# A change to a kernel

A Trainium2 kernel in raw Bass. Each change is traced through the code before it is run; then its result is given, and at the end why.

## The inputs

From the reference program:

~~~python
kernel_name = 'mk_macaron_d1_jaxref_r8_1b28fb'
~~~

The reference program's inputs, by name, type and shape:

~~~text
L0_attn_x: float32 [4, 512, 128]
L0_attn_in_proj_w: float32 [772, 128]
L0_attn_conv_w: float32 [512, 4]
L0_attn_conv_b: float32 [512]
L0_attn_dt_bias: float32 [4]
L0_attn_A_log: float32 [4]
L0_attn_D: float32 [4]
L0_attn_norm_w: float32 [256]
L0_attn_out_proj_w: float32 [128, 256]
L0_attn_ln_w: float32 [128]
L0_attn_ln_b: float32 [128]
L0_ffn_Wr: float32 [128, 8]
L0_ffn_br: float32 [8]
L0_ffn_W1: float32 [8, 128, 512]
L0_ffn_b1: float32 [8, 512]
L0_ffn_W2: float32 [8, 512, 128]
L0_ffn_b2: float32 [8, 128]
~~~

## The kernel

This version passes the check below. Parts that the changes do not touch are left out, as marked.

~~~python
import concourse.bass as bass
from concourse import mybir
from contextlib import ExitStack
F32 = mybir.dt.float32
BF16 = mybir.dt.bfloat16
I32 = mybir.dt.int32
U32 = mybir.dt.uint32
ALU = mybir.AluOpType
ACT = mybir.ActivationFunctionType
AX = mybir.AxisListType
ds = bass.ds
P = 128
BATCH, SEQ, D = 4, 512, 128
TOK = BATCH * SEQ
NT = TOK // P
NC = SEQ // P
NE, HID, KTOP = 8, 512, 2
HC = HID // P
NG = KTOP * NT
SLOT_TILES = NG + NE - 1
TRIO = 3
LAP = 2 * TRIO
TURNS = SLOT_TILES // LAP
assert LAP > SLOT_TILES - TURNS * LAP > 0
W1W = HID + HC
INNER, STATE, HEADS, HD, TAPS = 256, 128, 4, 64, 4
CONV = INNER + 2 * STATE
IC = INNER // P
VECS = NE * HC + CONV // P + IC
EPS = 1e-5
LEAST_DECAY = -100.0
RSQRT_SEED = float(0x5F3759DF)
Z0, DT0, X0 = 0, INNER, INNER + HEADS
WCOLS = 2 * INNER + 2 * STATE + HEADS
class Steps:
    def __init__(self, engine, sem):
        self.engine, self.sem, self.base, self.n, self.fixed = engine, sem, 0, 0, 0
    def done(self, instruction):
        instruction.then_inc(self.sem, 1)
        self.n += 1
    def settle(self):
        self.engine.wait_ge(self.sem, self.base + self.n)
    def link(self, instruction):
        self.done(instruction)
        self.settle()
    def enter(self, i, per):
        self.fixed = self.base + self.n
        self.base, self.n, self.per = self.fixed + i * per, 0, per
    def leave(self, count):
        assert self.n == self.per, (self.n, self.per)
        self.base, self.n = self.fixed + count * self.per, 0
BLOCKS = (2, 3, 0, 1, 4, 5)
def early(turn, u):
    return isinstance(turn, int) and turn * LAP + u < TRIO
def beyond(i, n):
    return not (isinstance(i, int) and i < n)
def in_steps(engine, ahead):
    def step(turn, u):
        for k in sorted(ahead, reverse=True):
            t, w = turn + (u + k) // LAP, (u + k) % LAP
            if not (isinstance(t, int) and t * LAP + w >= SLOT_TILES):
                ahead[k](t, w)
    for early_step in range(-max(ahead), 0):
        for k in sorted(ahead, reverse=True):
            if early_step + k >= 0:
                ahead[k](0, early_step + k)
# ... lines 67 to 73 left out
def tiles_of(u):
    return len(range(u, SLOT_TILES, LAP))
def row(tensor, t):
    return tensor[:, ds(t, 1), :].rearrange("p a c -> p (a c)")
def macaron_block(nc, x, in_proj_w, conv_w, conv_b, dt_bias, A_log, D_skip, norm_w, out_proj_w,
                  ln_w, ln_b, Wr, br, W1, b1, W2, b2, out):
    ctx = ExitStack()
    with ctx:
        def sb(name, shape, dt=F32):
            return ctx.enter_context(nc.sbuf_tensor(name, shape, dt))
        def sem(name):
            return ctx.enter_context(nc.semaphore(name))
        X = sb("X", [P, NT, D])
        XN = sb("XN", [P, NT, D])
        XNT = sb("XNT", [P, TOK])
# ... lines 89 to 96 left out
        WT = sb("WT", [P, WCOLS])
        out_rows = sb("out_rows", [P, INNER])
        WoT = sb("WoT", [P, IC, D])
        cw = sb("cw", [P, TAPS, TAPS])
# ... lines 101 to 108 left out
        lnb = sb("lnb", [P, D])
        ident = sb("ident", [P, P])
        ones = sb("ones", [P, P])
        upto = sb("upto", [P, P])
        after = sb("after", [P, P])
        before_bf = sb("before_bf", [P, P], BF16)
# ... lines 115 to 167 left out
        XG = [sb(f"XG{u}", [P, D]) for u in range(LAP)]
        XT = [sb(f"XT{u}", [P, P]) for u in range(TRIO)]
        W1B = [sb(f"W1B{u}", [P, W1W]) for u in range(TRIO)]
        H = [sb(f"H{u}", [P, HC, P]) for u in range(TRIO)]
        YS = [sb(f"YS{u}", [P, D]) for u in range(LAP)]
# ... lines 173 to 175 left out
        sp = [sb(f"sp{k}", [P, NT, HEADS]) for k in range(5)]
        dt = sb("dt", [P, NT, HEADS])
        la = sb("la", [P, NT, HEADS])
        decay = sb("decay", [P, 3, NT, HEADS])
        dtd = sb("dtd", [P, NT, HEADS])
        acc = [sb(f"acc{k}", [P, SEQ]) for k in range(TAPS)]
        conv = [sb(f"conv{k}", [P, SEQ]) for k in range(TAPS)]
        gz = Y12
        xdt = [sb(f"xdt{u}", [P, INNER]) for u in range(2)]
        xend = [sb(f"xend{u}", [P, INNER]) for u in range(2)]
        btok = [sb(f"btok{u}", [P, STATE]) for u in range(2)]
        gm = [sb(f"gm{u}", [P, P]) for u in range(2)]
        seg_rhs = [sb(f"seg_rhs{u}", [P, HEADS, P]) for u in range(2)]
        eseg = [sb(f"eseg{u}", [P, HEADS, P]) for u in range(2)]
        mix = [sb(f"mix{u}", [P, HEADS, P]) for u in range(2)]
        spare = sb("spare", [P, 1])
        S = sb("S", [P, INNER])
        S_kept = sb("S_kept", [P, INNER])
        yi = sb("yi", [P, INNER])
        yt = [sb(f"yt{u}", [P, INNER]) for u in range(2)]
        y2T = sb("y2T", [P, NC, IC, P])
        sq = [sb(f"sq{u}", [P, IC, P]) for u in range(2)]
        O = sb("O", [P, NT, D + 1])
        res, fin = Y1, Y2
        PS = [ctx.enter_context(nc.psum_tensor(f"PS{i}", [P, 512], F32)) for i in range(8)]
        xn_dram = nc.dram_tensor("xn_rows", [TOK, D], F32, kind="Internal").ap()
        y_dram = nc.dram_tensor("y_rows", [KTOP * TOK + SLOT_TILES * P, D], F32, kind="Internal").ap()
# ... lines 203 to 261 left out
        s_es = sem("s_es")
        s_xd = sem("s_xd")
        s_xe = sem("s_xe")
        s_gmm = sem("s_gmm")
        s_mix = sem("s_mix")
        s_yp = sem("s_yp")
        s_u = sem("s_u")
        s_S = sem("s_S")
        s_kept = sem("s_kept")
        s_yt = sem("s_yt")
        s_yT = sem("s_yT")
        s_y2 = sem("s_y2")
        s_sq = sem("s_sq")
        s_sqs = sem("s_sqs")
# ... lines 276 to 281 left out
        N_CONST = 10
        QUARTER = NG // 4
        EARLIER = NT - NC
        N_PARAMS = 12 + 2 * IC
        WR, PARAMS, WEIGHTS = 16 * 2, 16 * N_PARAMS, 16 * 3
        def wait_xn(engine, n, g):
            if g == 1:
                engine.wait_ge(s_xn[1], NC * (n + 1))
            else:
                engine.wait_ge(s_xn[0], NC * ((BATCH - 1) * n + max(g, 1)))
        @block.sync
        def _(sp_):
            for g in range(BATCH):
                sp_.dma_start(X[:, g * NC:(g + 1) * NC, :], xf[:, g * NC:(g + 1) * NC, :]).then_inc(s_x[g], 16)
            sp_.dma_start(WrS[:], Wr).then_inc(s_wr, 16)
            sp_.dma_start(BrS[:], br.partition_broadcast(P)).then_inc(s_wr, 16)
            params = [
                (vec_rows[0:NE * HC, :], b1.rearrange("e (c p) -> (e c) p", p=P)),
                (in_rows[:, 0:2, :], in_proj_w[0:INNER, :].rearrange("(c p) d -> p c d", p=P)),
                (in_rows[:, 2:6, :], in_proj_w[INNER:INNER + CONV, :].rearrange("(c p) d -> p c d", p=P)),
                (in_rows_dt[:], in_proj_w[INNER + CONV:INNER + CONV + HEADS, :]),
                (out_rows[:], out_proj_w),
                (cw[:], conv_w.rearrange("(c p) k -> p c k", p=P)),
                (vec_rows[NE * HC:NE * HC + TAPS, :], conv_b.rearrange("(c p) -> c p", p=P)),
                (vec_rows[NE * HC + TAPS:VECS, :], norm_w.rearrange("(c p) -> c p", p=P)),
                (dtb[:], dt_bias.partition_broadcast(P)), (alog[:], A_log.partition_broadcast(P)),
                (lnw[:], ln_w.partition_broadcast(P)), (lnb[:], ln_b.partition_broadcast(P)),
            ]
            params += [(Dch[k * HD:(k + 1) * HD, c:c + 1], D_skip[2 * c + k:2 * c + k + 1].partition_broadcast(HD))
                       for c in range(IC) for k in range(2)]
            assert len(params) == N_PARAMS
            for dst, src in params:
                sp_.dma_start(dst, src).then_inc(s_par, 16)
            for dst, src in (
                (W1S[:, :, 0:HID], W1.rearrange("e d h -> d e h")),
                (W2S[:].rearrange("p e c d -> p (e c) d"), W2.rearrange("e (c p) d -> p (e c) d", p=P)),
                (B2S[:], b2.partition_broadcast(P)),
            ):
                sp_.dma_start(dst, src).then_inc(s_w, 16)
            xn_v = xn_dram.rearrange("(t p) d -> p t d", p=P)
            y_v = y_dram[0:KTOP * TOK, :].rearrange("(k t p) d -> k p t d", p=P, k=KTOP)
            for layer in range(2):
                for g in range(BATCH):
                    wait_xn(sp_, 2 * layer, g)
                    sp_.dma_start(xn_v[:, g * NC:(g + 1) * NC, :], XN[:, g * NC:(g + 1) * NC, :]).then_inc(s_xnd, 16)
                for u in range(LAP):
                    sp_.wait_ge(s_sc[u], 16 * tiles_of(u) * (layer + 1))
                for g in (0, BATCH - 1, *range(1, BATCH - 1)):
                    for k, Y in enumerate((Y1, Y2)):
                        sp_.dma_start(Y[:, g * NC:(g + 1) * NC, :], y_v[k, :, g * NC:(g + 1) * NC, :]).then_inc(s_yl[g], 16)
            for g in range(BATCH):
                if g < BATCH - 1:
                    sp_.wait_ge(s_comb, 2 + g + 1)
                else:
                    sp_.wait_ge(s_comb_pool, 2)
                sp_.dma_start(of[:, g * NC:(g + 1) * NC, :], X[:, g * NC:(g + 1) * NC, :]).then_inc(s_out, 16)
            sp_.wait_ge(s_out, 16 * BATCH)
        def heads(ap):
            return ap.rearrange("p (h d) -> p h d", h=HEADS)
        def by_chunk(k, q):
            return (decay[:, k, ds(q, 1), :].rearrange("p a h -> p (a h)").unsqueeze(2)
                    .broadcast_to([P, HEADS, HD]))
        @block.gpsimd
        def _(pool):
            g = nc.gpsimd
            st = Steps(pool, s_pool)
            st.done(g.memset(ident[:], 0.0))
            st.done(g.memset(ones[:], 1.0))
            st.done(g.memset(upto[:], 1.0))
            st.done(g.memset(after[:], 1.0))
            st.done(g.memset(before_bf[:], 1.0))
            st.done(g.memset(ones_bf[:], 1.0))
            st.settle()
            g.affine_select(out=ident[:], in_=ident[:], compare_op=ALU.not_equal, fill=1.0, base=0,
                            pattern=[[-1, P]], channel_multiplier=1).then_inc(s_const, 1)
            g.affine_select(out=upto[:], in_=upto[:], compare_op=ALU.is_ge, fill=0.0, base=0,
                            pattern=[[1, P]], channel_multiplier=-1).then_inc(s_const, 1)
            g.affine_select(out=after[:], in_=after[:], compare_op=ALU.is_gt, fill=0.0, base=0,
                            pattern=[[-1, P]], channel_multiplier=1).then_inc(s_const, 1)
            g.affine_select(out=before_bf[:], in_=before_bf[:], compare_op=ALU.is_gt, fill=0.0, base=0,
                            pattern=[[1, P]], channel_multiplier=-1).then_inc(s_const, 1)
            small = dict(allow_small_or_imprecise_dtypes=True)
            g.iota(iota_e[:], pattern=[[1, NE]], base=0, channel_multiplier=0, **small).then_inc(s_const, 1)
            g.iota(iota_t[:], pattern=[[P, NT]], base=0, channel_multiplier=0, **small).then_inc(s_const, 1)
            g.iota(iota_st[:], pattern=[[1, SLOT_TILES]], base=0, channel_multiplier=0, **small).then_inc(s_const, 1)
            g.iota(iota_p[:], pattern=[[0, 1]], base=0, channel_multiplier=1, **small).then_inc(s_const, 1)
            g.iota(slot_id[:], pattern=[[P, SLOT_TILES]], base=0, channel_multiplier=1, **small).then_inc(s_const, 1)
            g.iota(group_val[:], pattern=[[1, NG]], base=-NG, channel_multiplier=0, **small).then_inc(s_const, 1)
            g.iota(iota_a[:], pattern=[[1, SLOT_TILES], [0, NG]], base=0, channel_multiplier=0, **small).then_inc(s_iota, 1)
            g.iota(iota_b[:], pattern=[[1, P], [0, NG]], base=0, channel_multiplier=0, **small).then_inc(s_iota, 1)
            def experts(layer):
                pool.wait_ge(s_xnd, 16 * BATCH * (layer + 1))
                pool.wait_ge(s_rows, layer + 1)
                def gather(j):
                    u = j % LAP
                    if j >= LAP:
                        pool.wait_ge(s_xt, layer * SLOT_TILES + j - LAP + 1)
                    g.indirect_dma_start(out=XG[u][:], out_offset=None, in_=xn_dram,
                                         in_offset=bass.IndirectOffsetOnAxis(ap=rows_in[:, j:j + 1], axis=0)
                                         ).then_inc(s_gath[u], 16)
                def scatter(j):
                    u = j % LAP
                    pool.wait_ge(s_yc, layer * SLOT_TILES + j + 1)
                    g.indirect_dma_start(out=y_dram, in_=YS[u][:], in_offset=None,
                                         out_offset=bass.IndirectOffsetOnAxis(ap=rows_out[:, j:j + 1], axis=0)
                                         ).then_inc(s_sc[u], 16)
# ... lines 388 to 399 left out
            def mixer():
                def segments(q, u):
                    if beyond(q, 2):
                        pool.wait_ge(s_seg, q - 1)
                    g.tensor_tensor(seg_rhs[u][:], upto[:].unsqueeze(1).broadcast_to([P, HEADS, P]),
                                    row(la, q).unsqueeze(2).broadcast_to([P, HEADS, P]), ALU.mult).then_inc(s_segr, 1)
                def mixing(q, u):
                    pool.wait_ge(s_gmm, q + 1)
                    pool.wait_ge(s_es, q + 1)
                    if beyond(q, 2):
                        pool.wait_ge(s_yp, q - 1)
                    g.tensor_tensor(mix[u][:], eseg[u][:], gm[u][:].unsqueeze(1).broadcast_to([P, HEADS, P]),
                                    ALU.mult).then_inc(s_mix, 1)
                def squares(q, u):
                    pool.wait_ge(s_sq, q + 1)
                    g.tensor_tensor(sq[u][:, 0, :], sq[u][:, 0, :], sq[u][:, 1, :], ALU.add).then_inc(s_sqs, 1)
# ... lines 416 to 424 left out
                def batch(b, last_batch=False):
                    for c in range(NC):
                        q = b * NC + c
                        u = c % 2
                        if not (last_batch and c >= NC - 2):
                            segments(q + 2, u)
                        if beyond(q, 3):
                            squares(q - 3, 1 - u)
                        mixing(q, u)
                        if 0 < c < NC - 1:
                            pool.wait_ge(s_S, b * (NC - 1) + c)
                            g.tensor_tensor(heads(S_kept[:]), heads(S[:]), by_chunk(2, q), ALU.mult).then_inc(s_kept, 1)
                batch(0)
                with pool.Fori(1, BATCH - 1) as b:
                    batch(b)
                batch(BATCH - 1, True)
                for q in range(NT - 3, NT):
                    squares(q, q % 2)
            experts(0)
            mixer()
            experts(1)
        @block.tensor
        def _(pe):
            mm = nc.tensor.matmul
            def keep_busy(n):
                for _ in range(n):
                    mm(PS[0][:, 0:P], ident[:], ones[:], start=True, stop=True)
            def norm_project(n, rhs, width, besides=None):
                def small(g):
                    bank = PS[1 if g == BATCH - 1 and not besides else 2]
                    pe.wait_ge(s_xnt, BATCH * n + g + 1)
                    for t in range(g * NC, (g + 1) * NC):
                        last = mm(bank[:, t * width:(t + 1) * width], XNT[:, t * P:(t + 1) * P], rhs,
                                  start=True, stop=True)
                    if g == BATCH - 1 or (g == BATCH - 2 and not besides):
                        last.then_inc(s_small, 1)
                if n:
                    pe.wait_ge(s_near, n)
                    keep_busy(26 if n == 1 else 20)
                for groups in ((0, 1), (2, 3)) if besides else ((0, 1), (2,), (3,)):
                    for k in groups:
                        wait_xn(pe, n, k)
                        for c in range(NC):
                            last = nc.tensor.transpose(PS[3 + k][:, c * P:(c + 1) * P], XN[:, k * NC + c, :], ident[:])
                        last.then_inc(s_lnT, 1)
                    if besides and 0 in groups:
# ... lines 471 to 475 left out
            def weights():
                pe.wait_ge(s_par, PARAMS)
                for c in range(4):
                    nc.tensor.transpose(PS[6][:, c * P:(c + 1) * P], in_rows[:, c, :], ident[:])
                for c in range(2):
                    nc.tensor.transpose(PS[7][:, c * P:(c + 1) * P], in_rows[:, 4 + c, :], ident[:])
                nc.tensor.transpose(PS[7][:, 256:256 + HEADS], in_rows_dt[:], ident[0:HEADS, 0:HEADS])
                nc.tensor.transpose(PS[7][:, 260:260 + VECS], vec_rows[:], ident[0:VECS, 0:VECS])
                for c in range(IC):
                    last = nc.tensor.transpose(PS[5][:, c * P:(c + 1) * P], out_rows[:, c * P:(c + 1) * P], ident[:])
                last.then_inc(s_prep, 1)
            def experts(layer):
                pe.wait_ge(s_picks, layer + 1)
                mm(PS[3][:, 0:NT * NE], before_bf[:], picks_bf[:], start=True, stop=True)
                mm(PS[4][:, 0:NT * NE], ones_bf[:], picks_bf[:], start=True, stop=True).then_inc(s_cnt, 1)
                pe.wait_ge(s_w1s, 1)
                pe.wait_ge(s_ids, 2 * (layer + 1))
                for q in range(NG):
                    if q % QUARTER == 0:
                        pe.wait_ge(s_ob, 4 * layer + q // QUARTER + 1)
                    last = mm(PS[5][:, 0:2 * SLOT_TILES], onehot_b[:, :, q], rhs_ids[:, :, :, q],
                              start=(q == 0), stop=(q == NG - 1))
                last.then_inc(s_idp, 1)
# ... lines 499 to 501 left out
                def turned(turn, u):
                    j = turn * LAP + u
                    pe.wait_ge(s_gath[u], 16 * (layer * tiles_of(u) + turn + 1))
                    if not (early(turn, u) and u == 0):
                        pe.wait_ge(s_xtc, B0 + j)
                    nc.tensor.transpose(PS[0][:, 0:P], XG[u][:], ident[:]).then_inc(s_xt, 1)
                def up(turn, u):
                    j = turn * LAP + u
                    w = u % TRIO
                    pe.wait_ge(s_xtc, B0 + j + 1)
                    pe.wait_ge(s_w1, B0 + j + 1)
                    for half, ready in enumerate((s_upa, s_upb)):
                        for c in range(2):
                            h = 2 * half + c
                            last = mm(PS[2 + TRIO * half + w][:, c * P:(c + 1) * P], W1B[w][:, h * P:(h + 1) * P],
                                      XT[w][:], start=True, stop=True)
                        last.then_inc(ready, 1)
                def down(turn, u):
                    j = turn * LAP + u
                    w = u % TRIO
                    e = pe.value_load(te_i[0:1, ds(j, 1)], min_val=0, max_val=NE - 1)
                    pe.wait_ge(s_ra, B0 + j + 1)
                    pe.wait_ge(s_rb, B0 + j + 1)
                    if not (early(turn, u) and u == 0):
                        pe.wait_ge(s_yc, B0 + j)
                    for c in range(HC):
                        last = mm(PS[1][:, 0:D], H[w][:, c, :], W2S[:, ds(e, 1), c, :].rearrange("p a d -> p (a d)"),
                                  start=(c == 0), stop=(c == HC - 1))
                    last.then_inc(s_y, 1)
                in_steps(pe, {2: turned, 1: up, 0: down})
            def mixer():
                def project(n, m):
                    k = BLOCKS[m]
                    if m == 0 and not beyond(n, 1):
                        pe.wait_ge(s_xnt, BATCH + 1)
                    if m >= 2:
                        pe.wait_ge(s_cv, n * TAPS + (m - 1))
                    elif beyond(n, 1):
                        pe.wait_ge(s_silu, n * 6 - 1 + m)
                    w0 = X0 + k * P if k < TAPS else Z0 + (k - TAPS) * P
                    mm(PS[m % 2][:], WT[:, w0:w0 + P], XNT[:, ds(n * SEQ, SEQ)], start=True,
                       stop=True).then_inc(s_proj, 1)
                def segments(q, u):
                    pe.wait_ge(s_segr, q + 1)
                    if beyond(q, 1):
                        pe.wait_ge(s_es, q)
                    mm(PS[5][:], after[:], seg_rhs[u][:].rearrange("p h t -> p (h t)"), start=True,
                       stop=True).then_inc(s_seg, 1)
                def batch(b, last_batch=False):
                    first = isinstance(b, int) and b == 0
                    def s1(c):
                        q = b * NC + c
                        tile = slice(c * P, (c + 1) * P)
                        if c == 0:
                            pe.wait_ge(s_silu, b * 6 + TAPS)
                        if c:
                            pe.wait_ge(s_xe, b * (NC - 1) + c)
                        elif not first:
                            pe.wait_ge(s_xd, q)
                        for i in range(IC):
                            nc.tensor.transpose(PS[2][:, i * P:(i + 1) * P], conv[i][:, tile], ident[:])
                        mm(PS[2][:, 2 * P:3 * P], conv[2][:, tile], conv[3][:, tile], start=True,
                           stop=True).then_inc(s_tr, 1)
                        if c < NC - 1:
                            if not (first and c == 0):
                                pe.wait_ge(s_bt, b * (NC - 1) + c)
                            if not first and c == 0:
                                pe.wait_ge(s_oc, q - 2)
                            if not first and c == 2:
                                pe.wait_ge(s_oc, q - 3)
                            nc.tensor.transpose(PS[4][:, 2 * P:3 * P], conv[2][:, tile], ident[:]).then_inc(s_trb, 1)
                    def s2(c):
                        q = b * NC + c
                        tile = slice(c * P, (c + 1) * P)
                        u = c % 2
                        if not (first and c == 0):
                            pe.wait_ge(s_yt, q)
                        for i in range(IC):
                            mm(PS[6][:, i * P:(i + 1) * P], conv[i][:, tile], diagD[:, i, :], start=(i == 0),
                               stop=False, skip_group_check=True)
                        pe.wait_ge(s_mix, q + 1)
                        pe.wait_ge(s_xd, q + 1)
                        for h in range(HEADS):
                            last = mm(PS[6][:, h * HD:(h + 1) * HD], mix[u][:, h, :], xdt[u][:, h * HD:(h + 1) * HD],
                                      start=False, stop=True, skip_group_check=True)
                        if c:
                            pe.wait_ge(s_S, b * (NC - 1) + c)
                            last = mm(PS[6][:, INNER:2 * INNER], conv[3][:, tile], S[:], start=True, stop=True,
                                      skip_group_check=True)
                        last.then_inc(s_yp, 1)
                        if c < NC - 1:
                            pe.wait_ge(s_bt, b * (NC - 1) + c + 1)
                            pe.wait_ge(s_xe, b * (NC - 1) + c + 1)
                            if not (first and c == 0):
                                pe.wait_ge(s_S, b * (NC - 1) + c)
                            mm(PS[3][:, 0:INNER], btok[u][:], xend[u][:], start=True, stop=True).then_inc(s_u, 1)
                    def s3(c):
                        q = b * NC + c
                        pe.wait_ge(s_yt, q + 1)
                        if not (first and c == 0):
                            pe.wait_ge(s_y2, q)
                        for i in range(IC):
                            last = nc.tensor.transpose(PS[7][:, i * P:(i + 1) * P], yt[c % 2][:, i * P:(i + 1) * P], ident[:])
                        last.then_inc(s_yT, 1)
                    if first:
                        pe.wait_ge(s_la, 1)
                        flat = la[:].rearrange("p t h -> p (t h)")
                        for k, m in enumerate((upto, after, ones)):
                            last = mm(PS[3][:, k * NT * HEADS:(k + 1) * NT * HEADS], m[:], flat, start=True, stop=True)
                        last.then_inc(s_dec, 1)
                    s1(0)
                    if first:
                        segments(0, 0)
                    if not last_batch:
                        project(b + 1, 0)
                    if first:
                        segments(1, 1)
                        pe.wait_ge(s_dece, 1)
                    for c in range(NC):
                        if c + 1 < NC:
                            s1(c + 1)
                        if c == NC - 1 and not last_batch:
                            segments(b * NC + c + 2, c % 2)
                        s2(c)
                        if not last_batch:
                            project(b + 1, c + 1)
                        if c < (NC - 2 if last_batch else NC - 1):
                            segments(b * NC + c + 2, c % 2)
                        if c:
                            s3(c - 1)
                        if not (first and c < 2):
                            pe.wait_ge(s_bt, b * (NC - 1) + min(c + 2, NC - 1))
                            project_out(b * NC + c - 2, (c - 2) % NC)
                    if not last_batch:
                        project(b + 1, TAPS + 1)
                    s3(NC - 1)
                def project_out(q, c):
                    pe.wait_ge(s_y2, q + 1)
                    if beyond(q, 1):
                        pe.wait_ge(s_oc, q)
                    for i in range(IC):
                        mm(PS[4][:, 0:D], y2T[:, c, i, :], WoT[:, i, :], start=(i == 0), stop=(i == IC - 1))
                    pe.wait_ge(s_sqs, q + 1)
                    mm(PS[4][:, D:D + 1], sq[c % 2][:, 0, :], ones[:, 0:1], start=True, stop=True).then_inc(s_o, 1)
                norm_project(1, WT[:, DT0:DT0 + HEADS], HEADS, lambda m: project(0, m))
                for m in range(2, TAPS + 2):
                    project(0, m)
                batch(0)
                with pe.Fori(1, BATCH - 1) as b:
                    batch(b)
                batch(BATCH - 1, True)
                project_out(NT - 2, NC - 2)
                project_out(NT - 1, NC - 1)
# ... lines 655 to 664 left out
        def _(act):
            A = nc.scalar.activation
            st = Steps(act, s_act)
            def norm(n, g):
                act.wait_ge(s_rs, n + 1)
                if n == 1:
                    act.wait_ge(s_xnd, 16 * BATCH)
                for t in range(g * NC, (g + 1) * NC):
                    A(XN[:, t, :], X[:, t, :], ACT.Identity, bias=shift[:, t:t + 1],
                      scale=rs[:, t:t + 1]).then_inc(s_xn[1], 1)
            def norm_project(n, besides=None):
                norm(n, 1)
                for g in range(BATCH):
                    act.wait_ge(s_lnT, BATCH * n + g + 1)
                    A(XNT[:, g * SEQ:(g + 1) * SEQ], PS[3 + g][:], ACT.Copy).then_inc(s_xnt, 1)
                    if g == 1 and besides:
                        besides(0)
                        besides(1)
            def weights():
                act.wait_ge(s_prep, 1)
                act.wait_ge(s_par, PARAMS)
                st.done(A(WT[:, Z0:Z0 + INNER], PS[6][:, 0:INNER], ACT.Copy))
                st.done(A(WT[:, X0:X0 + INNER], PS[6][:, INNER:2 * INNER], ACT.Copy))
                st.done(A(WT[:, X0 + INNER:X0 + CONV], PS[7][:, 0:2 * P], ACT.Copy))
                st.done(A(WT[:, DT0:DT0 + HEADS], PS[7][:, 256:256 + HEADS], ACT.Copy))
                st.done(A(W1S[:, :, HID:W1W], PS[7][:, 260:260 + NE * HC].rearrange("p (e c) -> p e c", e=NE), ACT.Copy))
# ... lines 691 to 704 left out
                def weights_of(turn, u):
                    j = turn * LAP + u
                    w = u % TRIO
                    e = act.value_load(te_i[0:1, ds(j, 1)], min_val=0, max_val=NE - 1)
                    if not early(turn, u):
                        act.wait_ge(s_upb, B0 + j - TRIO + 1)
                        act.wait_ge(s_ra, B0 + j - TRIO + 1)
                        act.wait_ge(s_rb, B0 + j - TRIO + 1)
                    A(W1B[w][:], W1S[:, ds(e, 1), :].rearrange("p a h -> p (a h)"), ACT.Copy).then_inc(s_w1, 1)
                def relu(turn, u):
                    j = turn * LAP + u
                    w = u % TRIO
                    act.wait_ge(s_upb, B0 + j + 1)
                    act.wait_ge(s_w1, B0 + j + 1)
                    if not early(turn, u):
                        act.wait_ge(s_y, B0 + j - TRIO + 1)
                    for c in range(2):
                        last = A(H[w][:, 2 + c, :], PS[2 + TRIO + w][:, c * P:(c + 1) * P], ACT.Relu,
                                 bias=W1B[w][:, HID + 2 + c:HID + 3 + c])
                    last.then_inc(s_rb, 1)
# ... lines 725 to 732 left out
            def mixer():
                def tap(n, m):
                    k = BLOCKS[m]
                    act.wait_ge(s_proj, n * 6 + (m + 1))
                    if beyond(n, 1):
                        act.wait_ge(s_silu, n * 6 - 6 + (m + 1))
                    A(acc[m][:], PS[m % 2][:], ACT.Identity, bias=cb[:, k:k + 1],
                      scale=cw[:, k, TAPS - 1:TAPS]).then_inc(s_tap, 1)
                def silu(n, m):
                    if m < TAPS:
                        act.wait_ge(s_cv, n * TAPS + (m + 1))
                        if beyond(n, 1):
                            act.wait_ge(s_yp, n * NC)
                        A(conv[BLOCKS[m]][:], acc[m][:], ACT.Silu).then_inc(s_silu, 1)
                    else:
                        act.wait_ge(s_proj, n * 6 + (m + 1))
                        A(gz[:, m - TAPS, ds(n * NC, NC), :].rearrange("p c t -> p (c t)"), PS[m % 2][:], ACT.Silu).then_inc(s_silu, 1)
                def decays(q, u):
                    act.wait_ge(s_seg, q + 1)
                    if beyond(q, 2):
                        act.wait_ge(s_mix, q - 1)
                    A(eseg[u][:].rearrange("p h t -> p (h t)"), PS[5][:], ACT.Exp).then_inc(s_es, 1)
                def copy_out(q):
                    act.wait_ge(s_o, q + 1)
                    A(row(O, q), PS[4][:, 0:D + 1], ACT.Copy).then_inc(s_oc, 1)
                def load_table(function):
                    A(spare[:], ones[:, 0:1], function).then_inc(s_table, 1)
                def batch(b, last_batch=False):
                    first = isinstance(b, int) and b == 0
                    def copy_b(c):
                        act.wait_ge(s_trb, b * (NC - 1) + (c + 1))
                        if c >= 2:
                            act.wait_ge(s_u, b * (NC - 1) + (c - 1))
                        elif not first:
                            act.wait_ge(s_u, b * (NC - 1))
                        A(btok[c % 2][:], PS[4][:, 2 * P:3 * P], ACT.Copy).then_inc(s_bt, 1)
                    def squares(c):
                        q = b * NC + c
                        act.wait_ge(s_y2, q + 1)
                        if not (first and c < 2):
                            act.wait_ge(s_o, q - 1)
                        A(sq[c % 2][:], y2T[:, c, :, :], ACT.Square).then_inc(s_sq, 1)
                    copy_b(0)
                    if first:
                        act.wait_ge(s_dec, 1)
                        A(decay[:].rearrange("p k t h -> p (k t h)"), PS[3][:, 0:3 * NT * HEADS],
# ... lines 779 to 781 left out
                    for c in range(NC):
                        if c + 1 < NC - 1:
                            copy_b(c + 1)
                        if not last_batch:
                            tap(b + 1, c)
                            if c == 0 and not first:
                                load_table(ACT.Exp)
                        if not (last_batch and c >= NC - 2):
# ... lines 790 to 795 left out
                        if c and c < NC - 1:
                            squares(c - 1)
                        if not (first and c < 2):
                            copy_out(b * NC + c - 2)
                    if not last_batch:
# ... lines 801 to 814 left out
                with act.Fori(1, BATCH - 1) as b:
                    batch(b)
                batch(BATCH - 1, True)
                copy_out(NT - 2)
                copy_out(NT - 1)
# ... lines 820 to 826 left out
        def _(dve):
# ... lines 828 to 832 left out
                def link(instruction):
                    nonlocal k
                    st.done(instruction)
                    if besides:
                        besides(k)
                        k += 1
                    st.settle()
# ... lines 840 to 844 left out
            def in_turn(action, tiles):
                return lambda k: action(tiles[k]) if k < len(tiles) else None
            def statistics(src, t):
                side.done(v.bn_stats(stats[:, t, :], src[:, t, :]))
            def scales(lo, hi, besides=None):
                side.settle()
                for t in range(lo, hi):
                    st.done(v.bn_aggr(mv[:, t, :], stats[:, t, :]))
                st.settle()
                st.link(v.tensor_scalar(rv[:, lo:hi], mv[:, lo:hi, 1], EPS, None, ALU.add))
                rsqrt(rs[:, lo:hi], rv[:, lo:hi], rt[:, lo:hi], besides)
            def norm(n, head, prepare):
                def apply(t):
                    v.tensor_scalar(XN[:, t, :], X[:, t, :], mv[:, t, 0:1], rs[:, t:t + 1],
                                    ALU.subtract, ALU.mult).then_inc(s_xn[0], 1)
# ... lines 860 to 869 left out
            def parameters():
                dve.wait_ge(s_par, PARAMS)
                dve.wait_ge(s_w1s, 1)
                for c in range(IC):
                    st.done(v.tensor_scalar(diagD[:, c, :], ident[:], Dch[:, c:c + 1], None, ALU.mult))
                st.settle()
            def route(layer):
# ... lines 877 to 924 left out
                def by_group(ap, n):
                    return ap[:].unsqueeze(1).broadcast_to([P, n, NG])
# ... lines 927 to 953 left out
                def copy_xt(turn, u):
                    j = turn * LAP + u
                    w = u % TRIO
                    dve.wait_ge(s_xt, B0 + j + 1)
                    if not early(turn, u):
                        dve.wait_ge(s_upb, B0 + j - TRIO + 1)
                    v.tensor_copy(XT[w][:], PS[0][:, 0:P]).then_inc(s_xtc, 1)
                def relu(turn, u):
                    j = turn * LAP + u
                    w = u % TRIO
                    dve.wait_ge(s_upa, B0 + j + 1)
                    dve.wait_ge(s_w1, B0 + j + 1)
                    for c in range(2):
                        last = v.tensor_scalar(H[w][:, c, :], PS[2 + w][:, c * P:(c + 1) * P],
                                               W1B[w][:, HID + c:HID + c + 1], 0.0, ALU.add, ALU.max)
                    last.then_inc(s_ra, 1)
                def add_bias(turn, u):
                    j = turn * LAP + u
                    e = dve.value_load(te_i[0:1, ds(j, 1)], min_val=0, max_val=NE - 1)
                    dve.wait_ge(s_y, B0 + j + 1)
                    if beyond(turn, 1):
                        dve.wait_ge(s_sc[u], 16 * (layer * tiles_of(u) + turn))
                    v.tensor_tensor(YS[u][:], PS[1][:, 0:D], row(B2S, e), ALU.add).then_inc(s_yc, 1)
                in_steps(dve, {2: copy_xt, 1: relu, 0: add_bias})
            def combine(layer, g):
                first_choice(layer, g)
                side.settle()
                for t in range(g * NC, (g + 1) * NC):
                    last = add_choice(1, Y2, t)
                last.then_inc(s_comb, 1)
            def add_choice(k, Y, t):
                return v.scalar_tensor_tensor(out=X[:, t, :], in0=Y[:, t, :], scalar=gate[:, k, t:t + 1],
                                              in1=X[:, t, :], op0=ALU.mult, op1=ALU.add)
            def first_choice(layer, g):
                dve.wait_ge(s_yl[g], 32 * (layer + 1))
                for t in range(g * NC, (g + 1) * NC):
                    side.done(add_choice(0, Y1, t))
            def time_steps(besides):
                def link(instruction):
                    st.done(instruction)
                    besides()
                    st.settle()
# ... lines 996 to 1010 left out
                st.link(v.tensor_scalar(z, dtr[:], 0.0, None, ALU.max))
                st.link(v.scalar_tensor_tensor(out=dt[:], in0=p, scalar=2.0, in1=z, op0=ALU.mult, op1=ALU.add))
                dve.wait_ge(s_w1s, 1)
                st.link(v.tensor_tensor(la[:], dt[:], expA[:].unsqueeze(1).broadcast_to([P, NT, HEADS]), ALU.mult))
                v.tensor_scalar(la[:], la[:], -1.0, LEAST_DECAY, ALU.mult, ALU.max).then_inc(s_la, 1)
                dve.wait_ge(s_dece, 1)
                st.link(v.tensor_tensor(dtd[:], dt[:], decay[:, 1, :, :], ALU.mult))
            def rms(lo, hi, besides=None):
                dve.wait_ge(s_oc, hi)
                st.link(v.tensor_scalar(rv[:, lo:hi], O[:, lo:hi, D], 1.0 / INNER, EPS, ALU.mult, ALU.add))
                rsqrt(rs[:, lo:hi], rv[:, lo:hi], rt[:, lo:hi], besides)
            def residual(lo, hi):
                for t in range(lo, hi):
                    side.done(v.scalar_tensor_tensor(out=res[:, t, :], in0=O[:, t, 0:D], scalar=rs[:, t:t + 1],
                                                     in1=XN[:, t, :], op0=ALU.mult, op1=ALU.add))
            def weigh(t):
                side.done(v.scalar_tensor_tensor(out=fin[:, t, :], in0=res[:, t, :], scalar=mv[:, t, 0:1], in1=lnw[:],
                                                 op0=ALU.subtract, op1=ALU.mult))
            def add_normed(t):
                side.done(v.scalar_tensor_tensor(out=X[:, t, :], in0=fin[:, t, :], scalar=rs[:, t:t + 1], in1=X[:, t, :],
                                                 op0=ALU.mult, op1=ALU.add))
            def finish_earlier(c):
                if c == 0:
                    rms(0, EARLIER - NC)
                elif c == 1:
                    residual(0, EARLIER - NC)
                elif c == 2:
                    rms(EARLIER - NC, EARLIER)
                    residual(EARLIER - NC, EARLIER)
                else:
                    side.settle()
                    for t in range(EARLIER):
                        statistics(res, t)
            def finish():
# ... lines 1045 to 1051 left out
                    add_normed(t)
                residual(EARLIER, NT)
                side.settle()
                for t in range(NT):
                    statistics(res if t >= EARLIER else X, t)
                side.settle()
                dve.sem_inc(s_near, 1)
                for t in range(NT):
                    st.done(v.bn_aggr(mv[:, t, :], stats[:, t, :]))
                st.settle()
                st.link(v.tensor_scalar(rv[:], mv[:, :, 1], EPS, None, ALU.add))
                rsqrt(rs[:], rv[:], rt[:], in_turn(weigh, range(EARLIER, NT)))
            def finish_last():
                side.settle()
                for t in range(EARLIER, NT):
                    add_normed(t)
                side.settle()
                for t in range(EARLIER, NT):
                    statistics(X, t)
            def mixer():
                def by_head(tensor, q):
                    return row(tensor, q).unsqueeze(2).broadcast_to([P, HEADS, HD])
                def tap(n, m, j):
                    back = TAPS - 1 - j
                    if j == 0:
                        dve.wait_ge(s_tap, n * TAPS + (m + 1))
                    else:
                        side.settle()
                    last = v.scalar_tensor_tensor(out=acc[m][:, back:SEQ], in0=PS[m % 2][:, 0:SEQ - back],
                                                  scalar=cw[:, BLOCKS[m], j:j + 1], in1=acc[m][:, back:SEQ],
                                                  op0=ALU.mult, op1=ALU.add)
                    if j < TAPS - 2:
                        side.done(last)
                    else:
                        last.then_inc(s_cv, 1)
                def taps(n, m):
                    for j in range(TAPS - 1):
                        tap(n, m, j)
                def batch(b, last_batch=False):
                    first = isinstance(b, int) and b == 0
                    def d1(c):
                        q = b * NC + c
                        u = c % 2
                        dve.wait_ge(s_tr, q + 1)
                        if not (first and c < 2):
                            dve.wait_ge(s_mix, q - 1)
                        v.tensor_tensor(gm[u][:], PS[2][:, INNER:INNER + P], upto[:], ALU.mult).then_inc(s_gmm, 1)
                        if not (first and c < 2):
                            dve.wait_ge(s_yp, q - 1)
                        v.tensor_tensor(heads(xdt[u][:]), heads(PS[2][:, 0:INNER]), by_head(dt, q),
                                        ALU.mult).then_inc(s_xd, 1)
                        if c < NC - 1:
                            if c >= 2:
                                dve.wait_ge(s_u, b * (NC - 1) + (c - 1))
                            elif not first:
                                dve.wait_ge(s_u, b * (NC - 1))
                            v.tensor_tensor(heads(xend[u][:]), heads(PS[2][:, 0:INNER]), by_head(dtd, q),
                                            ALU.mult).then_inc(s_xe, 1)
                    def d2(c, between):
                        q = b * NC + c
                        u = c % 2
                        between(0)
                        dve.wait_ge(s_yp, q + 1)
                        if c:
                            st.done(v.tensor_tensor(heads(yi[:]), heads(PS[6][:, INNER:2 * INNER]), by_chunk(0, q),
                                                    ALU.mult))
                        between(1)
                        if c < NC - 1:
                            dve.wait_ge(s_u, b * (NC - 1) + (c + 1))
                            if c:
                                dve.wait_ge(s_kept, b * (NC - 2) + c)
                                v.tensor_tensor(S[:], S_kept[:], PS[3][:, 0:INNER], ALU.add).then_inc(s_S, 1)
                            else:
                                v.tensor_copy(S[:], PS[3][:, 0:INNER]).then_inc(s_S, 1)
                        if not (first and c < 2):
                            dve.wait_ge(s_yT, q - 1)
                        if c:
                            st.settle()
                            v.tensor_tensor(yt[u][:], yi[:], PS[6][:, 0:INNER], ALU.add).then_inc(s_yt, 1)
                        else:
                            v.tensor_copy(yt[u][:], PS[6][:, 0:INNER]).then_inc(s_yt, 1)
                        between(2)
                    def d3(c):
                        q = b * NC + c
                        dve.wait_ge(s_yT, q + 1)
                        if c == 0:
                            dve.wait_ge(s_silu, (b + 1) * 6)
                        if not first:
                            dve.wait_ge(s_o, q - NC + 1)
                        v.tensor_tensor(y2T[:, c, :, :], PS[7][:, 0:INNER].rearrange("p (i t) -> p i t", i=IC),
                                        gz[:, :, ds(q, 1), :].rearrange("p i a t -> p i (a t)"), ALU.mult).then_inc(s_y2, 1)
                    d1(0)
                    for c in range(NC):
                        if c + 1 < NC:
                            d1(c + 1)
                        if c == NC - 1 and not last_batch:
                            taps(b + 1, c)
                        d2(c, (lambda k: None) if last_batch or c == NC - 1 else (lambda k: tap(b + 1, c, k)))
                        if c and c < NC - 1:
                            d3(c - 1)
                        if last_batch:
                            finish_earlier(c)
                    d3(NC - 2)
                    d3(NC - 1)
                for m in range(2):
                    taps(0, m)
                rest = [(m, j) for m in (2, 3) for j in range(TAPS - 1)]
                time_steps(lambda: tap(0, *rest.pop(0)) if rest else None)
                assert not rest
                before, before_side = st.n, side.n
                batch(0)
                steps, side_steps = st.n - before, side.n - before_side
                with dve.Fori(1, BATCH - 1) as b:
                    st.enter(b - 1, steps)
                    side.enter(b - 1, side_steps)
                    batch(b)
                    st.leave(BATCH - 2)
                    side.leave(BATCH - 2)
                batch(BATCH - 1, True)
            def on_arrival(t):
                if t % NC == 0:
                    dve.wait_ge(s_x[t // NC], 16)
                statistics(X, t)
            def first_choice_of_2(k):
                if k == 0:
                    dve.wait_ge(s_yl[2], 32)
                if k < NC:
                    side.done(add_choice(0, Y1, 2 * NC + k))
            def second_half_of_x():
                side.settle()
                for t in range(2 * NC, 3 * NC):
                    st.done(add_choice(1, Y2, t))
                st.settle()
                dve.wait_ge(s_comb_pool, 1)
                for t in range(2 * NC, NT):
                    statistics(X, t)
# ... lines 1188 to 1211 left out
_INS = ["L0_attn_x", "L0_attn_in_proj_w", "L0_attn_conv_w", "L0_attn_conv_b", "L0_attn_dt_bias", "L0_attn_A_log",
        "L0_attn_D", "L0_attn_norm_w", "L0_attn_out_proj_w", "L0_attn_ln_w", "L0_attn_ln_b", "L0_ffn_Wr", "L0_ffn_br",
        "L0_ffn_W1", "L0_ffn_b1", "L0_ffn_W2", "L0_ffn_b2"]
def kernel(**inputs):
# ... lines 1216 to 1221 left out
    for name in _INS:
        a = _np.ascontiguousarray(inputs[name])
        arrays[f"in_{name}"] = a
        args.append(nc.dram_tensor(f"in_{name}", a.shape, _mybir.dt.from_np(a.dtype), kind="ExternalInput").ap())
    out = nc.dram_tensor("out_x", (BATCH, SEQ, D), F32, kind="ExternalOutput").ap()
# ... lines 1227 to 1230 left out
~~~

## The check

Each version is built for the chip and then run in the instruction-level simulator with its race detector on. The run must end, and the outputs must be finite and agree with the reference within bounds. A version can fail by a data race, a semaphore race, a deadlock, NaN or inf, wrong values, a read of memory that it has not written, or a refusal by the build. The simulator fills memory that was never written with NaN and refuses most reads of bytes that still belong to an earlier tile.

## Change 1, to the kernel above

~~~diff
--- before.py
+++ after.py
@@ -554,13 +554,17 @@
                         tile = slice(c * P, (c + 1) * P)
                         if c == 0:
                             pe.wait_ge(s_silu, b * 6 + TAPS)
-                        if c:
-                            pe.wait_ge(s_xe, b * (NC - 1) + c)
+                        if c >= 2:
+                            pe.wait_ge(s_xe, b * (NC - 1) + (c - 1))
                         elif not first:
-                            pe.wait_ge(s_xd, q)
+                            if c:
+                                pe.wait_ge(s_xd, q - 1)
+                            else:
+                                pe.wait_ge(s_xe, b * (NC - 1))
+                        bank = PS[2 + c % 2]
                         for i in range(IC):
-                            nc.tensor.transpose(PS[2][:, i * P:(i + 1) * P], conv[i][:, tile], ident[:])
-                        mm(PS[2][:, 2 * P:3 * P], conv[2][:, tile], conv[3][:, tile], start=True,
+                            nc.tensor.transpose(bank[:, i * P:(i + 1) * P], conv[i][:, tile], ident[:])
+                        mm(bank[:, INNER:INNER + P], conv[2][:, tile], conv[3][:, tile], start=True,
                            stop=True).then_inc(s_tr, 1)
                         if c < NC - 1:
                             if not (first and c == 0):
@@ -594,12 +598,18 @@
                             pe.wait_ge(s_xe, b * (NC - 1) + c + 1)
                             if not (first and c == 0):
                                 pe.wait_ge(s_S, b * (NC - 1) + c)
-                            mm(PS[3][:, 0:INNER], btok[u][:], xend[u][:], start=True, stop=True).then_inc(s_u, 1)
+                            if c >= 2:
+                                pe.wait_ge(s_y2, q - 1)
+                            elif c == 0 and not first:
+                                pe.wait_ge(s_y2, q)
+                            mm(PS[7][:, INNER:2 * INNER], btok[u][:], xend[u][:], start=True, stop=True).then_inc(s_u, 1)
                     def s3(c):
                         q = b * NC + c
                         pe.wait_ge(s_yt, q + 1)
                         if not (first and c == 0):
                             pe.wait_ge(s_y2, q)
+                        if c + 1 < NC - 1:
+                            pe.wait_ge(s_S, b * (NC - 1) + (c + 2))
                         for i in range(IC):
                             last = nc.tensor.transpose(PS[7][:, i * P:(i + 1) * P], yt[c % 2][:, i * P:(i + 1) * P], ident[:])
                         last.then_inc(s_yT, 1)
@@ -1095,17 +1105,17 @@
                         dve.wait_ge(s_tr, q + 1)
                         if not (first and c < 2):
                             dve.wait_ge(s_mix, q - 1)
-                        v.tensor_tensor(gm[u][:], PS[2][:, INNER:INNER + P], upto[:], ALU.mult).then_inc(s_gmm, 1)
+                        v.tensor_tensor(gm[u][:], PS[2 + u][:, INNER:INNER + P], upto[:], ALU.mult).then_inc(s_gmm, 1)
                         if not (first and c < 2):
                             dve.wait_ge(s_yp, q - 1)
-                        v.tensor_tensor(heads(xdt[u][:]), heads(PS[2][:, 0:INNER]), by_head(dt, q),
+                        v.tensor_tensor(heads(xdt[u][:]), heads(PS[2 + u][:, 0:INNER]), by_head(dt, q),
                                         ALU.mult).then_inc(s_xd, 1)
                         if c < NC - 1:
                             if c >= 2:
                                 dve.wait_ge(s_u, b * (NC - 1) + (c - 1))
                             elif not first:
                                 dve.wait_ge(s_u, b * (NC - 1))
-                            v.tensor_tensor(heads(xend[u][:]), heads(PS[2][:, 0:INNER]), by_head(dtd, q),
+                            v.tensor_tensor(heads(xend[u][:]), heads(PS[2 + u][:, 0:INNER]), by_head(dtd, q),
                                             ALU.mult).then_inc(s_xe, 1)
                     def d2(c, between):
                         q = b * NC + c
@@ -1120,9 +1130,9 @@
                             dve.wait_ge(s_u, b * (NC - 1) + (c + 1))
                             if c:
                                 dve.wait_ge(s_kept, b * (NC - 2) + c)
-                                v.tensor_tensor(S[:], S_kept[:], PS[3][:, 0:INNER], ALU.add).then_inc(s_S, 1)
+                                v.tensor_tensor(S[:], S_kept[:], PS[7][:, INNER:2 * INNER], ALU.add).then_inc(s_S, 1)
                             else:
-                                v.tensor_copy(S[:], PS[3][:, 0:INNER]).then_inc(s_S, 1)
+                                v.tensor_copy(S[:], PS[7][:, INNER:2 * INNER]).then_inc(s_S, 1)
                         if not (first and c < 2):
                             dve.wait_ge(s_yT, q - 1)
                         if c:
~~~

### Trace

1. The hunks, in order.
- `s1`: the transposes of `conv[i]` and the B·C product go to `bank = PS[2 + c % 2]`. The waits become `s_xe >= 3b+c-1` for c>=2; outside the first batch, `s_xd >= q-1` for c=1 and `s_xe >= 3b` for c=0.
- `s2`: the state update moves from `PS[3][:, 0:INNER]` to `PS[7][:, INNER:2 * INNER]`, with `s_y2` waits for c=2 (`q-1`) and for c=0 outside the first batch (`q`).
- `s3`: a new wait `s_S >= 3b+c+2` for c=0 and c=1.
- `d1`: three reads follow to `PS[2 + u]`.
- `d2`: two S reads follow to `PS[7]`, columns 256:512.

2. Shapes and legality. `bank[:, INNER:INNER + P]` is columns 256:384, the same as the old `2 * P:3 * P`. The update fills 256 fp32 columns, ending at 512, the edge of one 2 KiB bank. Each DVE instruction still has at most one PSUM tensor input: `S_kept` and `PS[7]`, or `PS[2 + u]` and an SBUF tensor. In `d1`, `u = c % 2`, so reader and writer choose the same bank. No allocation grows.

3. Reuse of PS[2] (c=0, 2). Does each write follow the last read of the previous tenant?
- c=2 waits `s_xe >= 3b+1`. That is the last of `d1(0)`'s three reads (gmm, xd, xe), and the Trainium skill states that VectorE's queue is strict FIFO.
- c=0 for b=1 waits `s_xe >= 3`, the count left by `d1(2)` of batch 0. For b=3 it is 9, `d1(2)` of batch 2.
- c=0 in batch 0 has no bank wait, but PE has already waited `s_la >= 1`. The visible end of `time_steps` raises that after the dt projection has been consumed; the line reading that projection is not shown, and this order was not changed.

PS[2] is ordered.

4. Reuse of PS[3] (c=1, 3).
- c=3 waits `s_xe >= 3b+2`, which is `d1(1)`.
- c=1 for b=1 has q=5 and waits `s_xd >= 4`. The previous tenant is c=3 of batch 0, whose `d1(3)` ends at xd because xe exists only for `c < NC - 1`. Its xd is the fourth, and gmm precedes it.

Does c=1 of batch 0, with no such wait, overwrite the decay matmuls in PS[3] while ACT reads them? PE executes `pe.wait_ge(s_dece, 1)` before the loop, and `s1(1)` is the first statement in the loop. The line raising `s_dece` is left out, but DVE uses the same wait before it reads `decay`, so it stands for the finished Exp that reads PS[3].

5. What did the removed `s_xe >= 3b+c` carry besides the bank? PS[4]'s B transpose has its own `s_bt` and `s_oc` waits. For b=1, `s1(0)` waits `s_oc >= 2`, and `s1(2)` waits `s_oc >= 3`, covering `project_out(2)` issued in loop 0. `project_out(1)` was copied by the former. The `conv` tiles are overwritten by `silu`, which waits `s_yp >= n * NC`, and that follows every `s1` of the batch on PE. `gm`, `xdt` and `xend` keep their waits in `d1`. Nothing else depended on it.

6. PS[7] now has two halves in one bank, so the Trainium skill's collision rule per bank and quadrant covers PE writing one half while DVE reads the other. PE order within a batch is u0, u1, T0, u2, T1, T2, T3 (u the update, T the transpose of `yt`). DVE order is S0, S1, y2(0), S2, y2(1), y2(2), y2(3).
- u0, b=1: `s_S >= 3` and `s_y2 >= 4`: all earlier reads are done.
- u1: `s_S >= 3b+1`, so S0 is done; no T has intervened.
- T0: `s_S >= 3b+2`, so S1 is done, and `s_y2 >= 4b`.
- u2: `s_S >= 3b+2`, `s_y2 >= q-1 = 4b+1`, so y2(0) is done.
- T1: `s_S >= 3b+3`, `s_y2 >= 4b+1`.
- T2: `s_y2 >= 4b+2`; S2 was already awaited by T1. T3: `s_y2 >= 4b+3`.

Batch 0's u0 has no added wait. Bank 7's last visible earlier ACT reader, the expert `relu`, is ordered through `s_rb` in `down`. Every write meets an idle bank.

7. Can `start=True` on u destroy live data? It clears bits of the whole bank, not data, and neither half accumulates over several matmuls. By step 6 no unread half exists when the other is written anyway. In `s1`, the product's start clears bits beside finished transposes, also harmless.

8. Deadlock: does T0's wait for S1 wait on anything behind T0?
- S1 needs yp(1) and u1, issued by `s2(1)` before T0, and `s_kept` from pool step c=1. That pool step needs `s_S >= 3b+1`, es(4b+1), produced earlier, and old squares.
- DVE reaches S1 past `tap(b+1, 1, 0)` and `tap(b+1, 1, 1)`. These need ACT `tap(b+1, 1)`, fed by `project(b+1, 1)` in PE loop 0.
- ACT loop 0's `copy_out(4b-2)` is fed by PE loop 0. `d2`'s own `s_yT` wait comes after S1.

No cycle appears.

9. u2's wait for y2(0): `d3(0)` needs T0 (PE loop 1, earlier), gz's silu for this batch, and `project_out(4b-4)` from the batch before. DVE reaches it after `d2(1)`, whose `s_yT` wait is `4b`. `d2(1)`'s producers were issued by loop 1.

T1's wait for S2: `d2(2)` needs `d1(3)`, fed by `s1(3)` at the top of loop 2, then u2 and kept(2). Its taps need ACT loop 2's tap, after ACT `squares(0)` (y2(0)) and `copy_out(4b-1)`, whose `project_out` closes PE loop 1. All precede T1.

10. Last batch, b=3. `finish_earlier(0)` waits `s_oc >= 8`, from batch 2. `finish_earlier(2)` waits `s_oc >= 12`, which needs `project_out(11)` in PE loop 1, behind T0 and hence S1; DVE did S1 at c=1. T1 needs `s_S >= 12`, which DVE's `d2(2)` supplies before it reaches `finish_earlier(2)`. The total 3·4 = 12 makes the threshold reachable.

11. After the mixer, PE reuses PS[3] and PS[7]. `s2(3)` of the last batch waits `s_xd >= 16`, covering the last PS[3] read; `project_out(15)` waits `s_y2 >= 16`, covering the last PS[7] read. New semaphore waits are on counters raised only by DVE in order, and all are thresholds, so no other increment can meet them.

12. Weighing. Parts of `batch` on ACT are not printed. The riskiest new access is u2 into PS[7] beside y2(0), closed by `pe.wait_ge(s_y2, q - 1)`; its mirror, T0 beside S1, is closed by the new `s_S` wait. The forecast is a pass, with a hidden wait in ACT closing a cycle as the residual risk.

Verdict before the run: it passes the check (chance of passing: 90 in 100).

### Result

The version passed the check.

## Why change 1 passed

A near version failed with a data race:

~~~text
PsumBankConflict: PSUM bank conflict (core 0): DVE READ(PS3) and the earlier PE WRITE(PS3) both use PSUM bank 3, partitions 0-31, and nothing orders them: the earlier instruction is PE instruction #538 and engine DVE is only synchronized with PE instructions through #530.
Prior Instruction I-1982 :  PE Matmult wait:S[s_xe]>=1 out=[dt.float32@PS3_set:[[512, 128], [1, 256]]] in=[dt.float32@xend0_set:[[256, 128], [1, 256]], dt.float32@btok0_set:[[128, 128], [1, 128]]] start_tensor_calc=True stop_tensor_calc=True tile_size=(128, 128) tile_position=(0, 0)  update:S[s_u]++1
[cut]
~~~

From that version to this one:

~~~diff
--- before.py
+++ after.py
@@ -337,6 +337,4 @@
                 sp_.dma_start(of[:, g * NC:(g + 1) * NC, :], X[:, g * NC:(g + 1) * NC, :]).then_inc(s_out, 16)
             sp_.wait_ge(s_out, 16 * BATCH)
-        x_by_token = (PS[2][:, 0:INNER], PS[3][:, INNER:2 * INNER])
-        CB = (PS[2][:, INNER:INNER + P], PS[7][:, INNER:INNER + P])
         def heads(ap):
             return ap.rearrange("p (h d) -> p h d", h=HEADS)
@@ -564,7 +562,8 @@
                             else:
                                 pe.wait_ge(s_xe, b * (NC - 1))
+                        bank = PS[2 + c % 2]
                         for i in range(IC):
-                            nc.tensor.transpose(x_by_token[c % 2][:, i * P:(i + 1) * P], conv[i][:, tile], ident[:])
-                        mm(CB[c % 2], conv[2][:, tile], conv[3][:, tile], start=True,
+                            nc.tensor.transpose(bank[:, i * P:(i + 1) * P], conv[i][:, tile], ident[:])
+                        mm(bank[:, INNER:INNER + P], conv[2][:, tile], conv[3][:, tile], start=True,
                            stop=True).then_inc(s_tr, 1)
                         if c < NC - 1:
@@ -600,5 +599,9 @@
                             if not (first and c == 0):
                                 pe.wait_ge(s_S, b * (NC - 1) + c)
-                            mm(PS[3][:, 0:INNER], btok[u][:], xend[u][:], start=True, stop=True).then_inc(s_u, 1)
+                            if c >= 2:
+                                pe.wait_ge(s_y2, q - 1)
+                            elif c == 0 and not first:
+                                pe.wait_ge(s_y2, q)
+                            mm(PS[7][:, INNER:2 * INNER], btok[u][:], xend[u][:], start=True, stop=True).then_inc(s_u, 1)
                     def s3(c):
                         q = b * NC + c
@@ -606,4 +609,6 @@
                         if not (first and c == 0):
                             pe.wait_ge(s_y2, q)
+                        if c + 1 < NC - 1:
+                            pe.wait_ge(s_S, b * (NC - 1) + (c + 2))
                         for i in range(IC):
                             last = nc.tensor.transpose(PS[7][:, i * P:(i + 1) * P], yt[c % 2][:, i * P:(i + 1) * P], ident[:])
@@ -1101,8 +1106,8 @@
                         if not (first and c < 2):
                             dve.wait_ge(s_mix, q - 1)
-                        v.tensor_tensor(gm[u][:], CB[u], upto[:], ALU.mult).then_inc(s_gmm, 1)
+                        v.tensor_tensor(gm[u][:], PS[2 + u][:, INNER:INNER + P], upto[:], ALU.mult).then_inc(s_gmm, 1)
                         if not (first and c < 2):
                             dve.wait_ge(s_yp, q - 1)
-                        v.tensor_tensor(heads(xdt[u][:]), heads(x_by_token[u]), by_head(dt, q),
+                        v.tensor_tensor(heads(xdt[u][:]), heads(PS[2 + u][:, 0:INNER]), by_head(dt, q),
                                         ALU.mult).then_inc(s_xd, 1)
                         if c < NC - 1:
@@ -1111,5 +1116,5 @@
                             elif not first:
                                 dve.wait_ge(s_u, b * (NC - 1))
-                            v.tensor_tensor(heads(xend[u][:]), heads(x_by_token[u]), by_head(dtd, q),
+                            v.tensor_tensor(heads(xend[u][:]), heads(PS[2 + u][:, 0:INNER]), by_head(dtd, q),
                                             ALU.mult).then_inc(s_xe, 1)
                     def d2(c, between):
@@ -1126,7 +1131,7 @@
                             if c:
                                 dve.wait_ge(s_kept, b * (NC - 2) + c)
-                                v.tensor_tensor(S[:], S_kept[:], PS[3][:, 0:INNER], ALU.add).then_inc(s_S, 1)
+                                v.tensor_tensor(S[:], S_kept[:], PS[7][:, INNER:2 * INNER], ALU.add).then_inc(s_S, 1)
                             else:
-                                v.tensor_copy(S[:], PS[3][:, 0:INNER]).then_inc(s_S, 1)
+                                v.tensor_copy(S[:], PS[7][:, INNER:2 * INNER]).then_inc(s_S, 1)
                         if not (first and c < 2):
                             dve.wait_ge(s_yT, q - 1)
~~~

The hardest place was bank sharing between the state update and DVE readers. The skill's PSUM page says two engines on one bank and quadrant collide even at disjoint columns; that rule decides the case.

The near version put the odd-chunk transposes of `conv[i]` in `PS[3][:, INNER:2 * INNER]`, and left the update in `PS[3][:, 0:INNER]`. The message names the PE matmul on PS3 that waits `S[s_xe]>=1` and increments `s_u`: batch 0's first update. Of the `d1` calls it needs only `d1(0)`. `d1(1)` then reads the other half of PS3 for `xdt` and `xend`, and in the first batch waits on no `s_u`. The DVE read is likely one of those; the message does not print its instruction.

Here PS[3] serves the odd-chunk transposes of `conv[i]` and B·C, and the update writes `PS[7][:, INNER:2 * INNER]`. That bank's other tenant is the transpose of `yt`, so alternation needs both directions closed. `pe.wait_ge(s_y2, q - 1)` (for c=2: 4b+1) holds update 2 until `d3(0)` has read. `pe.wait_ge(s_S, b * (NC - 1) + (c + 2))` (3b+2, 3b+3) holds transposes 0 and 1 until S1 and S2 have read updates 1 and 2. Removing these waits individually: not run.

On a chip. No chip run of this version is shown, and a pass in the simulator leaves that open.

The trace in hindsight. The forecast was right. Step 6 decided it: its PE and DVE orders and thresholds (3b+1, 3b+2, 3b+3; 4b+1 to 4b+3) recount correctly. Steps 3 and 4 close PS[2] and PS[3]. Step 4 inferred from the left-out `s_dece` increment that the Exp had finished with PS[3]; step 8 took es(4b+1) as issued earlier, though ACT's `decays` calls are not printed; step 3 left the dt projection's reader open. The pass settles these in the simulator: no conflict in PS[3] or PS[2], and no hidden ACT wait closing a cycle.

To carry over. When matmul outputs are moved between PSUM banks, list every engine access to each shared bank, disjoint columns included, and check that each PE write waits for the other half's last read and that each DVE read cannot overlap a PE write to the other half, issued earlier or later.
